# A change to a kernel

A Trainium2 kernel in raw Bass. Each change is traced through the code before it is run; then its result is given, and at the end why.

## The inputs

From the reference program:

~~~python
kernel_name = 'mk_macaron_d1_jaxref_r8_2f255a'
_drawn_inputs = setup_inputs
def setup_inputs(seed: int=0):
    np.random.seed(seed)
    _w = jnp.asarray
    def _L0_attn_setup():
        import jax, jax.numpy as jnp
        import numpy as np
        D_INNER = 256
        D_STATE = 16
        key = jax.random.key(seed)
        k1, k2 = jax.random.split(key)
        B, L = (4, 256)
        x = jax.random.normal(k1, (B, L, D_INNER), dtype=jnp.float32)
        A_init = jnp.arange(1, D_STATE + 1, dtype=jnp.float32)
        A_log = jnp.log(jnp.broadcast_to(A_init[None, :], (D_INNER, D_STATE)))
        D = jnp.ones((D_INNER,), dtype=jnp.float32)
        fan_in = D_INNER
        bound = 1.0 / np.sqrt(fan_in)
        W_xproj = jax.random.uniform(k2, (D_INNER + 2 * D_STATE, D_INNER), minval=-bound, maxval=bound, dtype=jnp.float32)
        return {'x': x, 'A_log': A_log, 'D': D, 'W_xproj': W_xproj}
    _L0_attn_in = _L0_attn_setup()
    def _L0_ffn_setup():
        import jax, jax.numpy as jnp
        import numpy as np
        E, TOPK, H, I, NSH = (8, 2, 256, 640, 2)
        B, S = (2, 128)
        key = jax.random.key(seed)
        ks = jax.random.split(key, 8)
        sc = 0.02
        return {'x': jax.random.normal(ks[0], (B, S, H), dtype=jnp.float32), 'w_router': jax.random.normal(ks[1], (E, H), dtype=jnp.float32), 'wg': jax.random.normal(ks[2], (E, I, H), dtype=jnp.float32) * sc, 'wu': jax.random.normal(ks[3], (E, I, H), dtype=jnp.float32) * sc, 'wd': jax.random.normal(ks[4], (E, H, I), dtype=jnp.float32) * sc, 'sg': jax.random.normal(ks[5], (NSH, I, H), dtype=jnp.float32) * sc, 'su': jax.random.normal(ks[6], (NSH, I, H), dtype=jnp.float32) * sc, 'sd': jax.random.normal(ks[7], (NSH, H, I), dtype=jnp.float32) * sc}
    _L0_ffn_in = _L0_ffn_setup()
    _d = {'L0_attn_x': _L0_attn_in['x'], 'L0_attn_A_log': _L0_attn_in['A_log'], 'L0_attn_D': _L0_attn_in['D'], 'L0_attn_W_xproj': _L0_attn_in['W_xproj'], 'L0_ffn_w_router': _L0_ffn_in['w_router'], 'L0_ffn_wg': _L0_ffn_in['wg'], 'L0_ffn_wu': _L0_ffn_in['wu'], 'L0_ffn_wd': _L0_ffn_in['wd'], 'L0_ffn_sg': _L0_ffn_in['sg'], 'L0_ffn_su': _L0_ffn_in['su'], 'L0_ffn_sd': _L0_ffn_in['sd']}
    _x0 = _d['L0_attn_x']
    _d['L0_attn_x'] = jax.random.normal(jax.random.fold_in(jax.random.key(seed), 1), (4, 256, 256), dtype=_x0.dtype)
    del _x0
    return _d
def setup_inputs(seed=0):
    import zlib
    import numpy as np
    out = dict(_drawn_inputs(seed))
    spreads = {'L0_attn_D': (1.0, 0.2)}
    factors = {'L0_ffn_w_router': 4.585, 'L0_ffn_wg': 3.966, 'L0_ffn_wu': 3.882, 'L0_ffn_wd': 3.939}
    for name, (base, spread) in spreads.items():
        noise = np.random.default_rng([zlib.crc32(name.encode()), seed]).standard_normal(out[name].shape)
        drawn = base * np.exp(spread * noise) if base else spread * noise
        out[name] = jnp.asarray(drawn.astype(out[name].dtype))
    for name, factor in factors.items():
        out[name] = (out[name] * factor).astype(out[name].dtype)
    return out
~~~

## The kernel

This version passes the check below. Parts that the changes do not touch are left out, as marked.

~~~python
import concourse.bass as bass
from concourse import mybir
from contextlib import ExitStack
P = 128
B, L, H = 4, 256, 256
N = 16
E, I, NSH = 8, 640, 2
HALF = 512
TT = HALF // P
KC = H // P
IC = I // P
GU = 2 * I
NE = E + NSH
XE = H + 2 * N
WHOLE = 5
GROUP = 32
# ... lines 17 to 19 left out
FREE0 = STATIC0 + MT * 3 * GROUP
OWN = [g for tile in MIXED for g in tile]
ROOM = [(P if e < WHOLE else 0) + GROUP * OWN.count(e) for e in range(E)]
GROUPS_MAX = 30
OVER_MAX = GROUPS_MAX - MT
ROWS = -(-(FREE0 + GROUPS_MAX * GROUP + P - GROUP) // P) * P
CLEARED = ROWS // P
# ... lines 27 to 33 stand in the diff
SHARED = [[("shared", E + k, t) for t in range(TT)] for k in range(NSH)]
ROUTED = [("whole", e, e) for e in range(WHOLE)] + [("mixed", None, m) for m in range(MT)]
ORDERS = [SHARED[0] + SHARED[1][:2] + ROUTED + SHARED[1][2:],
# ... lines 37 to 39 left out
SEGS = len(ORDERS)
SEG_TILES = len(ORDERS[0])
TILES = SEGS * SEG_TILES
# ... lines 43 to 69 left out
def half_states(first, n, part):
    a = PER_TILE * (n - first) - 1
    a, b = (a, a + 2) if part == 0 else (a + 2, a + PER_TILE)
    if n == first:
        a, b = (0, 0) if part == 0 else (0, 2)
    return range(a, b)
def slot_loads(h, m):
    return h * len(range(m % SLOTS, N, SLOTS)) + m // SLOTS + 1
HALVES = KC * N
PER_TILE = 3
SLOTS = 3
S1, S2, S3 = SEG_TILES, 2 * SEG_TILES, 3 * SEG_TILES
# ... lines 82 to 97 stand in the diff
]
def last_ahead_of_overflow(s):
    last = None
    for step in SCHEDULE:
        if step[0] in ("tiles", "scan"):
            last = step[2] - 1
        elif step[0] == "second":
            last = step[1]
        elif step == ("O", s):
            return last
NORM = {key: k for k, key in enumerate(x[1:] for x in SCHEDULE if x[0] == "N1")}
def build(nc, x_in, alog_in, d_in, wx_in, wr_in, wg_in, wu_in, wd_in, sg_in, su_in, sd_in,
          ident_in, upper_in, keys_in, slots_in, plan_in, out):
    fp32 = mybir.dt.float32
    i32 = mybir.dt.int32
# ... lines 113 to 115 left out
    xg_dram = [nc.dram_tensor(f"xg_rows{s}", [TT * P + ROWS, H], fp32, kind="Internal").ap() for s in range(2)]
    yg_dram = [nc.dram_tensor(f"yg_rows{s}", [ROWS, H], fp32, kind="Internal").ap() for s in range(2)]
    bc_dram = nc.dram_tensor("bc_rows", [2, 2 * N, HALF], fp32, kind="Internal").ap()
    ctx = ExitStack()
    with ctx:
        def sb(name, shape, dt=fp32):
            return ctx.enter_context(nc.sbuf_tensor(name, shape, dt))
        def sem(name):
            return ctx.enter_context(nc.semaphore(name))
        w_gu = sb("w_gu", [P, NE * KC * GU])
        w_dn = sb("w_dn", [P, NE * IC * H])
# ... lines 127 to 133 stand in the diff
        dpar = sb("dpar", [P, KC])
        aneg = sb("aneg", [P, KC * N])
        keys = sb("keys", [P, TT, E])
# ... lines 137 to 143 stand in the diff
        xt = sb("xt", [P, 2, KC, P])
        hb = sb("hb", [P, 2, I])
        ob = sb("ob", [P, 2, H])
# ... lines 147 to 152 left out
        xn = {"P": region[:, 0:1024].rearrange("p (t h) -> p t h", t=TT),
              "A": region[:, 1024:2048].rearrange("p (t h) -> p t h", t=TT)}
        bx = region[:, 1024:2048].rearrange("p (d t) -> p d t", d=KC)
        dt = region[:, 2048:3072].rearrange("p (d t) -> p d t", d=KC)
        dtx = region[:, 3072:4096].rearrange("p (d t) -> p d t", d=KC)
        xnt = sb("xnt", [P, KC, HALF])
# ... lines 159 to 164 stand in the diff
        st = sb("st", [P, TT, 6])
        mv = sb("mv", [P, TT, 2])
# ... lines 167 to 170 left out
        ex = sb("ex", [P, TT, E])
# ... lines 172 to 181 left out
        tf = sb("tf", [P, GROUPS_MAX])
# ... lines 183 to 188 left out
        ps = ctx.enter_context(nc.psum_tensor("ps", [P, 8 * 512], fp32))
# ... lines 190 to 193 left out
        bank6 = ps[:, 6 * 512:7 * 512]
        bank7 = ps[:, 7 * 512:8 * 512]
# ... lines 196 to 209 left out
        s_rows = [sem(f"s_rows{s}") for s in range(SEGS)]
# ... lines 211 to 220 left out
        s_xnt = sem("s_xnt")
        s_lg = sem("s_lg")
        s_neg = sem("s_neg")
        s_ex = sem("s_ex")
# ... lines 225 to 228 left out
        s_sc = [sem(f"s_sc{s}") for s in range(SEGS)]
# ... lines 230 to 236 left out
        s_bcs = sem("s_bcs")
        s_bcd = [sem(f"s_bcd{k}") for k in range(2)]
        s_boot = sem("s_boot")
        s_bcl = [sem(f"s_bcl{k}") for k in range(SLOTS)]
# ... lines 241 to 244 left out
        s_hc = sem("s_hc")
        s_acc = sem("s_acc")
# ... lines 247 to 253 stand in the diff
        s_h = sem("s_h")
        s_tr6 = sem("s_tr6")
# ... lines 256 to 263 left out
        s_odone = sem("s_odone")
        over_sems = ("oxg", "otr", "oxt", "ogu", "otanh", "oa", "oh", "ohp", "oht", "odn", "oev", "oy")
# ... lines 266 to 273 stand in the diff
        block = ctx.enter_context(nc.Block())
        @block.sync
        def _(sp):
            sp.dma_start(xres[:, 0:TT, :], x_in[0:HALF, :].rearrange("(t p) h -> p t h", p=P)).then_inc(s_xin, 16)
            for dst, src in ((ident[:, :], ident_in), (wr[:, :, :], wr_in), (keys[:, :, :], keys_in),
# ... lines 279 to 283 left out
            sp.dma_start(xg_dram[0][TT * P:TT * P + CLEARED * P, :].rearrange("(p a) h -> p a h", p=P),
                         zeros.rearrange("p (a h) -> p a h", a=1).to_broadcast([P, CLEARED, H])
                         ).then_inc(s_clr[0], 16)
            for dst, src in ((aneg[:, :], alog_in), (dpar[:, :], d_in), (wx[:, :, :], wx_in)):
# ... lines 288 to 292 left out
            def load_rows(n):
                q, m, rows = n % 2, index_of(n), xg_dram[segment(n) % 2]
                if kind_of(n) == "mixed":
                    a, b = TT * P + FREE0 + m * GROUP, TT * P + STATIC0 + m * 3 * GROUP
                    sp.dma_start(xg[0:GROUP, q, :], rows[a:a + GROUP, :]).then_inc(s_xg[q], 16)
                    sp.dma_start(xg[GROUP:P, q, :], rows[b:b + 3 * GROUP, :]).then_inc(s_xg[q], 16)
# ... lines 299 to 301 left out
            def store_rows(n):
# ... lines 303 to 306 left out
                if kind_of(n) == "mixed":
                    a, b = FREE0 + m * GROUP, STATIC0 + m * 3 * GROUP
                    sp.dma_start(rows[a:a + GROUP, :], ob[0:GROUP, q, :]).then_inc(s_y[q], 16)
                    sp.dma_start(rows[b:b + 3 * GROUP, :], ob[GROUP:P, q, :]).then_inc(s_y[q], 16)
                else:
                    sp.dma_start(rows[m * P:(m + 1) * P, :], ob[:, q, :]).then_inc(s_y[q], 16)
            def fetch_rows(m):
# ... lines 314 to 316 left out
                if m == first_shared_load(s):
                    sp.wait_ge(s_rows[s], 16)
                if m == first_routed(s):
                    sp.wait_ge(s_sc[s], N_SC)
# ... lines 321 to 323 left out
            def body(n):
                near = n + 4 < TILES and segment(n + 4) == segment(n)
                if near:
                    fetch_rows(n + 4)
                if routed(n):
                    store_rows(n)
                if not near:
                    fetch_rows(n + 4)
            def load_bc(h, m):
                sp.dma_start(bcs[m % SLOTS], bc_dram[h].rearrange("(c m) t -> m c t", c=2)[m:m + 1]
                             .to_broadcast([P, 2, HALF])).then_inc(s_bcl[m % SLOTS], 16)
            def states(first, n, part, h):
                for g in half_states(first, n, part):
                    m = g // KC + SLOTS
                    if g % KC == KC - 1 and m < N:
                        sp.wait_ge(s_hc, HALVES * h + g + 1)
                        load_bc(h, m)
            for step in SCHEDULE:
                kind = step[0]
                if kind == "start":
                    for e in EARLY:
                        load_weights(e)
                elif kind == "tiles":
                    for n in range(step[1], step[2]):
                        body(n)
                elif kind == "second":
                    body(step[1])
                elif kind == "scan":
                    first, last, h = step[1:]
                    sp.wait_ge(s_bcd[h], 16)
# ... lines 354 to 362 stand in the diff
                        body(n)
                        states(first, n, 1, h)
                elif kind == "O":
# ... lines 366 to 368 left out
                    sp.wait_ge(s_sc[s], N_SC)
# ... lines 370 to 372 left out
                    more = sp.value_load(limit[0:1, s:s + 1], min_val=0, max_val=OVER_MAX)
                    with sp.If(more > 0):
                        with sp.Fori(0, OVER_MAX) as i:
                            with sp.If(more > i):
                                sp.dma_start(xg_o, xg_dram[s % 2][bass.ds(i * GROUP + (TT * P + FREE0 + MT * GROUP), P), :]
# ... lines 378 to 388 left out
                elif kind == "C" and step[1] == 3 and step[3] == TT:
                    sp.wait_ge(s_comb, 4 * TT)
                    sp.wait_ge(s_ev, TILES - 1)
                    sp.dma_start(out[HALF:-P, :].rearrange("(t p) h -> p t h", p=P),
                                 xres[:, TT:2 * TT - 1, :]).then_inc(s_fin, 16)
            sp.wait_ge(s_ev, TILES)
# ... lines 395 to 397 left out
        def _(pe):
            held = []
            def banks_free():
                for semaphore, value in held:
# ... lines 402 to 404 left out
            def gate_up_fixed(n, c0, c1):
                p, e, t = n % 2, expert_of(n), index_of(n)
                for c in range(c0, c1):
                    for k in range(KC):
                        x = xt[:, p, k, :] if loaded(n) else xnt[:, k, t * P:(t + 1) * P]
                        last = nc.tensor.matmul(gup(p)[:, c * P:(c + 1) * P], w_gu4[:, e, k, c * P:(c + 1) * P], x,
                                                start=(k == 0), stop=(k == KC - 1))
                return last
            def gate_up_mixed(n, free, c0, c1):
                p = n % 2
                for a in range(c0, c1, 512):
                    b = min(a + 512, c1)
                    for k in range(KC):
                        for j in range(4):
# ... lines 419 to 423 left out
                            last = nc.tensor.matmul(gup(p)[r:r + GROUP, a:b], xt[:, p, k, r:r + GROUP], w,
                                                    start=(k == 0), stop=(k == KC - 1))
                return last
            def gate_up(n, free, c0, c1):
                return gate_up_mixed(n, free, c0 * P, c1 * P) if kind_of(n) == "mixed" else gate_up_fixed(n, c0, c1)
# ... lines 429 to 434 left out
            def down_mixed(n, free):
                p = n % 2
                for c in range(IC):
                    for j in range(4):
                        r = j * GROUP
                        if j == 0:
                            w = w_dn[:, bass.ds(free * (IC * H) + c * H, H)]
                        else:
                            w = w_dn4[:, MIXED[index_of(n)][j - 1], c, :]
                        ins = nc.tensor.matmul(outp(p)[r:r + GROUP, :], hb[:, p, c * P + r:c * P + r + GROUP], w,
                                               start=(c == 0), stop=(c == IC - 1))
                return ins
            def turn_rows(rows, dst):
                for k in range(KC):
                    last = nc.tensor.transpose(dst[:, k * P:(k + 1) * P], rows[:, k * P:(k + 1) * P], ident[:, :])
                return last
            def turn_hidden(h, dst):
                for c in range(IC):
# ... lines 453 to 459 stand in the diff
                if kind_of(n) == "mixed":
# ... lines 461 to 465 left out
            free = {}
            def rows_of(n):
                if n + 2 < TILES and loaded(n + 2):
                    pe.wait_ge(s_xg[n % 2], 16 * moves(n + 2, n % 2, loaded))
                    turn_rows(xg[:, n % 2, :], rows_turned(n % 2)).then_inc(s_tr, 1)
            def rest_of_gate_up(n):
                if n < TILES:
# ... lines 473 to 479 stand in the diff
                    first_use(n + 1, 1)
# ... lines 481 to 491 stand in the diff
                if kind_of(n) == "mixed":
                    pe.wait_ge(s_ht, mixed_upto(n))
                    down_mixed(n, free[n]).then_inc(s_dn, 1)
                else:
                    pe.wait_ge(s_h, n + 1)
                    rows_of(n)
                    down_fixed(n).then_inc(s_dn, 1)
            def body(n):
                first(n)
                second(n)
            def overflow(s):
# ... lines 503 to 505 left out
                more = pe.value_load(limit[0:1, s:s + 1], min_val=0, max_val=OVER_MAX)
# ... lines 507 to 540 left out
            for _ in range(FILL):
                nc.tensor.matmul(gup(0)[:, 0:H], ones[:, :], zeros, start=True, stop=True)
            pe.wait_ge(s_cst, 16 * N_CST)
            for step in SCHEDULE:
                kind = step[0]
                if kind == "T":
                    k = NORM[step[1:]]
                    banks_free()
                    for t in range(TT):
                        pe.wait_ge(s_xn, TT * k + t + 1)
                        for d in range(KC):
                            at = (t // 2 * 4 + d * 2 + t % 2) * P
                            last = nc.tensor.transpose(both_banks[:, at:at + P],
                                                       xn[step[1]][:, t, d * P:(d + 1) * P], ident[:, :])
                        if t % 2 == 1:
                            last.then_inc(s_xnp, 1)
# ... lines 557 to 570 stand in the diff
                    banks_free()
                    flat = both[:, :, :].rearrange("p t e -> p (t e)")
                    nc.tensor.matmul(bank7[:, 0:TT * E], upper[:, :], flat, start=True, stop=True)
                    nc.tensor.matmul(bank7[:, TT * E:2 * TT * E], ones[:, :], flat, start=True,
                                     stop=True).then_inc(s_rk, 1)
                    held[:] = [(s_rkc, s + 1)]
# ... lines 577 to 591 stand in the diff
                            pe.wait_ge(s_bcs, h + 1)
                        for d in range(KC):
                            last = nc.tensor.matmul(both_banks[:, o * HALF:(o + 1) * HALF],
                                                    wx[:, d, o * P:(o + 1) * P], xnt[:, d, :],
                                                    start=(d == 0), stop=(d == KC - 1))
                        last.then_inc(s_dtr, 1)
                    held[:] = [(s_dt, KC * (h + 1))]
                elif kind == "Y":
# ... lines 600 to 602 left out
                    for t in range(TT):
                        for d in range(KC):
                            last = nc.tensor.transpose(both_banks[:, (t * KC + d) * P:(t * KC + d + 1) * P],
                                                       xnt[:, d, t * P:(t + 1) * P], ident[:, :])
                        if t % 2 == 1:
                            last.then_inc(s_yt, 1)
                    held[:] = [(s_yadd, h + 1)]
                elif kind in ("tiles", "scan"):
                    for n in range(step[1], step[2]):
# ... lines 612 to 617 stand in the diff
                    overflow(step[1])
        @block.scalar
        def _(act):
# ... lines 621 to 625 left out
            def tanh(n):
                p = n % 2
                act.wait_ge(s_gate, n + 1)
                nc.scalar.activation(hb[:, p, :], gup(p)[:, 0:I], ACT.Tanh, scale=0.5).then_inc(s_tanh, 1)
            def first(n):
                q = n % 2
                if kind_of(n) == "mixed":
                    act.wait_ge(s_tr6, mixed_upto(n))
                    if n + 2 < TILES:
                        act.wait_ge(s_tr, turned(n + 2))
                    nc.scalar.activation(hb[:, q, :], hidden_turned(q), ACT.Copy).then_inc(s_ht, 1)
                if n + 1 < TILES:
                    if n > 0:
                        act.wait_ge(s_dn, n)
                    tanh(n + 1)
            def second(n):
                q = n % 2
                if n + 2 < TILES and loaded(n + 2):
                    act.wait_ge(s_tr, turned(n + 2))
                    nc.scalar.activation(xt[:, q, :, :].rearrange("p k m -> p (k m)"), rows_turned(q),
                                         ACT.Copy).then_inc(s_xtc, 1)
                if routed(n):
                    act.wait_ge(s_dn, n + 1)
                    before = moves(n - 1, q, routed)
                    if before:
                        act.wait_ge(s_y[q], 16 * before)
                    nc.scalar.activation(ob[:, q, :], outp(q), ACT.Copy).then_inc(s_ev, 1)
# ... lines 653 to 661 stand in the diff
                if n == 9:
                    act.wait_ge(s_zero, 1)
                    clear(xg_dram[1][TT * P:TT * P + CLEARED * P, :], CLEARED, s_clr[1])
# ... lines 665 to 670 stand in the diff
                act.wait_ge(s_pos, s + 1)
                more = act.value_load(limit[0:1, s:s + 1], min_val=0, max_val=OVER_MAX)
# ... lines 673 to 696 left out
            def states(first, n, part, h):
                for g in half_states(first, n, part):
                    m, d = g // KC, g % KC
                    if g == KC:
                        act.wait_ge(s_dtx, KC * (h + 1))
                        for k in range(KC):
                            ins = nc.scalar.activation(xnt[:, k, :], xnt[:, k, :], ACT.Copy, scale=dpar[:, k:k + 1])
# ... lines 704 to 707 left out
                        act.wait_ge(s_hc, HALVES * h + g - KC + 1)
                    bank = state_banks[:, d, :].rearrange("p (b t) -> p b t", b=2)
# ... lines 710 to 715 stand in the diff
                if kind == "T":
                    for b in range(2):
                        act.wait_ge(s_xnp, 2 * NORM[step[1:]] + b + 1)
# ... lines 719 to 739 stand in the diff
                    for n in range(step[1], step[2]):
                        body(n)
                elif kind == "scan":
                    start, last, h = step[1:]
                    for n in range(start, last):
                        states(start, n, 0, h)
                        body(n)
# ... lines 747 to 754 stand in the diff
        def _(pool):
            nc.gpsimd.memset(mhalf[:, :], -0.5).then_inc(s_ones, 1)
            pool.wait_ge(s_ones, 2)
            for step in SCHEDULE:
                kind = step[0]
                if kind == "N1":
                    pool.wait_ge(s_var, NORM[step[1:]] + 1)
                    nc.gpsimd.tensor_tensor(rs[:, :], ve[:, :], mhalf[:, :], ALU.pow).then_inc(s_pow, 1)
                elif kind == "N2":
                    if step[1] == "P" and first_shared_load(step[2]) is not None:
                        s = step[2]
                        pool.wait_ge(s_xn, TT * (NORM["P", s] + 1))
                        if s >= 2:
                            pool.wait_ge(s_tr, turned((s - 1) * SEG_TILES - 1))
                        pool.dma_start(xg_dram[s % 2][0:HALF, :].rearrange("(t p) h -> p t h", p=P),
                                       xn["P"]).then_inc(s_rows[s], 16)
                elif kind == "S":
                    s, part = step[1:]
                    if part == 1:
                        pool.wait_ge(s_sc[s], N_SC // 2)
# ... lines 775 to 780 left out
                    for t in range(part * (TT // 2), (part + 1) * (TT // 2)):
                        for j in range(2):
                            nc.gpsimd.indirect_dma_start(
                                out=xg_dram[s % 2],
                                out_offset=bass.IndirectOffsetOnAxis(ap=pos[:, s, j, t:t + 1], axis=0),
                                in_=xn["P"][:, t, :], in_offset=None).then_inc(s_sc[s], 16)
                elif kind == "G":
# ... lines 788 to 791 left out
                    if s == 2:
                        pool.wait_ge(s_sc[3], N_SC)
# ... lines 794 to 797 left out
                    for t in range(TT):
                        for j in range(2):
                            nc.gpsimd.indirect_dma_start(
                                out=gat[:, t, j, :], out_offset=None, in_=yg_dram[s % 2],
                                in_offset=bass.IndirectOffsetOnAxis(ap=ypos[:, s, j, t:t + 1], axis=0)
                                ).then_inc(s_gat[t], 16)
                        if t == TT // 2 - 1:
                            for u in range(TT // 2):
                                pool.wait_ge(s_gat[u], 2 * 16 * (s + 1))
# ... lines 807 to 813 stand in the diff
                        m, d = g // KC, g % KC
                        pool.wait_ge(s_bcl[m % SLOTS], 16 * slot_loads(h, m))
                        if m > 0:
                            pool.wait_ge(s_scan, HALVES * h + g - KC + 1)
                        nc.gpsimd.tensor_tensor(bx[:, d, :], dtx[:, d, :], bcs[m % SLOTS][:, 0, :],
                                                ALU.mult).then_inc(s_bx, 1)
# ... lines 820 to 822 left out
                    for g in range(HALVES):
# ... lines 824 to 830 left out
                        nc.gpsimd.tensor_tensor(xnt[:, d, :], xnt[:, d, :], hh[:, d, :], ALU.add).then_inc(s_acc, 1)
        @block.vector
        def _(dve):
# ... lines 834 to 842 left out
            def hidden(n):
# ... lines 844 to 846 left out
                nc.vector.scalar_tensor_tensor(out=h, in0=h, scalar=1.0, in1=gup(p)[:, 0:I],
                                               op0=ALU.add, op1=ALU.mult).then_inc(s_a, 1)
                dve.wait_ge(s_a, n + 1)
                dve.wait_ge(s_up, n + 1)
                nc.vector.tensor_tensor(h, h, gup(p)[:, I:GU], ALU.mult).then_inc(s_h, 1)
            def first(n):
                if n + 1 < TILES:
                    hidden(n + 1)
            def second(n):
                q = n % 2
                if not routed(n):
                    x = xres[:, segment(n) % 2 * TT + index_of(n), :]
                    dve.wait_ge(s_dn, n + 1)
                    nc.vector.scalar_tensor_tensor(out=x, in0=outp(q), scalar=0.25, in1=x,
                                                   op0=ALU.mult, op1=ALU.add).then_inc(s_ev, 1)
            def body(n):
                first(n)
                second(n)
            def overflow(s):
# ... lines 866 to 868 left out
                with dve.If(more > 0):
                    with dve.Fori(0, OVER_MAX) as i:
                        with dve.If(more > i):
                            dve.wait_ge(o["otanh"], i + 1)
                            nc.vector.scalar_tensor_tensor(out=hb_o, in0=hb_o, scalar=1.0, in1=gup(q)[:, 0:I],
                                                           op0=ALU.add, op1=ALU.mult).then_inc(o["oa"], 1)
                            dve.wait_ge(o["oa"], i + 1)
                            nc.vector.tensor_tensor(hb_o, hb_o, gup(q)[:, I:GU], ALU.mult).then_inc(o["oh"], 1)
# ... lines 877 to 881 left out
            def states(those, h):
                for g in those:
# ... lines 884 to 886 left out
                    nc.vector.tensor_tensor_scan(state_banks[:, d, :], state_banks[:, d, :], bx[:, d, :], 0.0,
                                                 ALU.mult, ALU.add).then_inc(s_scan, 1)
# ... lines 889 to 891 left out
                    nc.vector.tensor_tensor(hh[:, d, :], state_banks[:, d, :], bcs[m % SLOTS][:, 1, :],
                                            ALU.mult).then_inc(s_hc, 1)
# ... lines 894 to 903 left out
            def norm(k, kind, half):
                src = xres[:, half * TT:(half + 1) * TT, :]
                dve.wait_ge(s_pow, k + 1)
                link(nc.vector.tensor_tensor(rt[:, :], rs[:, :], rs[:, :], ALU.mult))
                link(nc.vector.tensor_tensor(rt[:, :], rt[:, :], ve[:, :], ALU.mult))
                link(nc.vector.tensor_scalar(rt[:, :], rt[:, :], -0.5, 1.5, ALU.mult, ALU.add))
                link(nc.vector.tensor_tensor(rt[:, :], rt[:, :], rs[:, :], ALU.mult))
                if kind == "P" and half == 1 and k == NORM["P", 1]:
                    dve.wait_ge(s_rows[0], 16)
                    dve.wait_ge(s_sc[0], N_SC)
# ... lines 914 to 924 stand in the diff
                for top, one in ((m1, one1), (m2, one2)):
                    link(nc.vector.tensor_reduce(top[:, :], sc[:, :, :], AX.X, ALU.max))
                    link(nc.vector.tensor_tensor(eq[:, :, :], sc[:, :, :], over_e(top[:, :]), ALU.is_equal))
                    link(nc.vector.tensor_tensor(eq[:, :, :], eq[:, :, :], keys[:, :, :], ALU.mult))
                    link(nc.vector.tensor_reduce(kk[:, :], eq[:, :, :], AX.X, ALU.max))
                    link(nc.vector.tensor_tensor(one[:, :, :], keys[:, :, :], over_e(kk[:, :]), ALU.is_equal))
                    if one is one1:
                        link(nc.vector.scalar_tensor_tensor(out=sc[:, :, :], in0=one[:, :, :], scalar=-2.0,
                                                            in1=sc[:, :, :], op0=ALU.mult, op1=ALU.add))
                nc.vector.tensor_tensor(both[:, :, :], one1[:, :, :], one2[:, :, :], ALU.add).then_inc(s_oh, 1)
                link(nc.vector.tensor_tensor(kk[:, :], m1[:, :], m2[:, :], ALU.add))
                link(nc.vector.reciprocal(kk[:, :], kk[:, :]))
                link(nc.vector.tensor_scalar(kk[:, :], kk[:, :], 0.25, None, ALU.mult))
                nc.vector.tensor_tensor(wgt[:, s, 0, :], m1[:, :], kk[:, :], ALU.mult)
                link(nc.vector.tensor_tensor(wgt[:, s, 1, :], m2[:, :], kk[:, :], ALU.mult))
            def route_rows(s):
                dve.wait_ge(s_rk, s + 1)
                nc.vector.tensor_copy(eq[:, :, :].rearrange("p t e -> p (t e)"), bank7[:, 0:TT * E])
                nc.vector.tensor_copy(tot[:, :, :].rearrange("p t e -> p (t e)"),
                                      bank7[:, TT * E:2 * TT * E]).then_inc(s_rkc, 1)
# ... lines 945 to 958 left out
                nc.vector.scalar_tensor_tensor(out=sc[:, :, :], in0=eq[:, :, :], scalar=P - 0.5,
                                               in1=over_t(step_on), op0=ALU.is_gt, op1=ALU.mult)
                link(nc.vector.tensor_tensor(both[:, :, :], eq[:, :, :], over_t(room), ALU.is_ge))
                link(nc.vector.tensor_tensor(both[:, :, :], both[:, :, :], over_t(ebase[:, :]), ALU.mult))
# ... lines 963 to 965 left out
                nc.vector.tensor_tensor(one1[:, :, :], one1[:, :, :], eq[:, :, :], ALU.mult)
                link(nc.vector.tensor_tensor(one2[:, :, :], one2[:, :, :], eq[:, :, :], ALU.mult))
# ... lines 968 to 973 left out
                link(nc.vector.tensor_tensor(
                    over, slots[:, :].rearrange("p (j a) -> p j a", a=1).to_broadcast([P, GROUPS_MAX, E]),
# ... lines 976 to 982 stand in the diff
                for t in range(t0, t1):
                    dve.wait_ge(s_gat[t], 2 * 16 * (s + 1))
                    for j in range(2):
                        ins = nc.vector.scalar_tensor_tensor(out=x[:, t, :], in0=gat[:, t, j, :],
                                                             scalar=wgt[:, s, j, t:t + 1], in1=x[:, t, :],
                                                             op0=ALU.mult, op1=ALU.add)
# ... lines 989 to 1006 left out
            for step in SCHEDULE:
                kind = step[0]
                if kind == "N1":
                    if step[1:] == ("P", 1):
                        dve.wait_ge(s_xin2, 16)
                    if step[1] == "A":
                        dve.wait_ge(s_ev, (step[2] + 1) * SEG_TILES)
                    variance(NORM[step[1:]], step[1], step[2] % 2)
# ... lines 1015 to 1021 stand in the diff
                        dve.wait_ge(s_alog, 1)
# ... lines 1023 to 1028 stand in the diff
                    combine(*step[1:])
# ... lines 1030 to 1036 stand in the diff
                                                       in1=dt[:, d, :], op0=ALU.max, op1=ALU.add).then_inc(s_dt, 1)
                        dve.wait_ge(s_dt, KC * h + d + 1)
                        dve.wait_ge(s_xnt, 2 * (NORM["A", h] + 1))
                        nc.vector.tensor_tensor(dtx[:, d, :], dt[:, d, :], xnt[:, d, :], ALU.mult).then_inc(s_dtx, 1)
# ... lines 1041 to 1048 left out
                elif kind == "tiles":
                    for n in range(step[1], step[2]):
                        body(n)
                    done = step[2]
                elif kind == "scan":
                    start, last, h = step[1:]
                    for n in range(start, last):
# ... lines 1056 to 1059 left out
                        body(n)
                        states(behind, h)
# ... lines 1062 to 1067 stand in the diff
                elif kind == "O":
                    overflow(step[1])
def kernel(L0_attn_x, L0_attn_A_log, L0_attn_D, L0_attn_W_xproj, L0_ffn_w_router, L0_ffn_wg, L0_ffn_wu,
           L0_ffn_wd, L0_ffn_sg, L0_ffn_su, L0_ffn_sd):
    import numpy as np
    import concourse.bacc as bacc
    from concourse.bass_utils import run_bass_kernel_spmd
    def split_in(w):
        w = np.swapaxes(np.asarray(w), -1, -2)
        w = w.reshape(w.shape[:-2] + (w.shape[-2] // P, P, w.shape[-1]))
        return np.swapaxes(w, -3, -2)
    expert_key = np.broadcast_to(np.arange(E, 0, -1, dtype=np.float32), (P, TT, E))
    slot = np.broadcast_to(np.arange(GROUPS_MAX, dtype=np.float32), (P, GROUPS_MAX))
    room_groups = [r // GROUP for r in ROOM]
    plan = np.concatenate([np.asarray(v, np.float32).ravel() for v in (ROOM, BASE, STEP, OVER, room_groups)])
    plan = np.broadcast_to(plan, (P, plan.size))
    ins = {
# ... lines 1085 to 1091 stand in the diff
        "upper": np.triu(np.ones((P, P), np.float32), 1),
        "keys": expert_key, "slots": slot, "plan": plan,
    }
    ins = {k: np.ascontiguousarray(v) for k, v in ins.items()}
    nc = bacc.Bacc("TRN2", target_bir_lowering=False, num_devices=1)
    args = [nc.dram_tensor("in_" + k, v.shape, mybir.dt.from_np(v.dtype), kind="ExternalInput").ap() for k, v in ins.items()]
    out = nc.dram_tensor("out", (B * L, H), mybir.dt.float32, kind="ExternalOutput").ap()
    build(nc, *args, out)
    got = run_bass_kernel_spmd(nc, [{"in_" + k: v for k, v in ins.items()}], core_ids=[0])
    return np.asarray(got.results[0]["out"]).reshape(B, L, H)
~~~

## The check

Each version is built for the chip and then run in the instruction-level simulator with its race detector on. The run must end, and the outputs must be finite and agree with the reference within bounds. A version can fail by a data race, a semaphore race, a deadlock, NaN or inf, wrong values, a read of memory that it has not written, or a refusal by the build. The simulator fills memory that was never written with NaN and refuses most reads of bytes that still belong to an earlier tile. The race detector takes semaphore waits and drains, with what follows from them, as order. Queue order serves between TensorE's matmuls and transposes, except in the row-tile case below; on another engine it does not order a compute instruction's write after an earlier compute instruction's read, whatever the distance. It also counts as data races, when nothing orders them, two engines on one PSUM bank and 32-partition quadrant, reads included; two matmuls from different row tiles of one tiling mode into one bank and quadrant; and two Pool instructions in which different Q7 cores both read or both write the same 16 partitions, the cores being counted from each operand's start partition. A wait on an engine's compute instruction covers its earlier compute instructions. Most reads of SBUF or PSUM bytes last written under another tensor's name are refused, padding included.

## Change 1, to the kernel above

~~~diff
--- before.py
+++ after.py
@@ -27,7 +27,7 @@
 OVER_ROW = FREE0 + MT * GROUP
 OVER_CLEARED = (ROWS - OVER_ROW) // P
 STEPS = 16
-FILL = 15
+FILL = 12
 BASE = [P * e if e < WHOLE else STATIC0 + GROUP * OWN.index(e) for e in range(E)]
 STEP = [STATIC0 + GROUP * OWN.index(e) - P - P * e if e < WHOLE and e in OWN else 0 for e in range(E)]
 OVER = [FREE0 - ROOM[e] - BASE[e] - STEP[e] for e in range(E)]
@@ -82,16 +82,16 @@
 SCHEDULE = [
     ("N1", "P", 0), ("N2", "P", 0), ("T", "P", 0), ("R1", 0), ("start",), ("R2", 0), ("S", 0, 0), ("S", 0, 1),
     ("tiles", 0, 6), ("N1", "P", 1), ("N2", "P", 1), ("tiles", 6, 8), ("T", "P", 1), ("tiles", 8, 9), ("R1", 1),
-    ("tiles", 9, 10), ("R2", 1), ("S", 1, 0), ("S", 1, 1), ("tiles", 10, S1 - 2), ("O", 0), ("G", 0),
+    ("scored", 9, 1), ("second", 9), ("R2", 1), ("S", 1, 0), ("S", 1, 1), ("tiles", 10, S1 - 2), ("O", 0), ("G", 0),
     ("tiles", S1 - 2, S1 - 1), ("C", 0, 0, 2), ("tiles", S1 - 1, S1), ("C", 0, 2, 3), ("first", S1), ("C", 0, 3, TT),
     ("N1", "A", 0), ("second", S1), ("N2", "A", 0), ("first", S1 + 1), ("T", "A", 0), ("second", S1 + 1), ("X1", 0),
     ("scan", S1 + 2, S1 + 13, 0), ("first", S1 + 13), ("Y", 0), ("N1", "P", 2), ("N2", "P", 2), ("second", S1 + 13),
     ("O", 1), ("G", 1), ("first", S1 + 14), ("T", "P", 2), ("second", S1 + 14), ("R1", 2),
-    ("tiles", S1 + 15, S1 + 16), ("R2", 2), ("S", 2, 0), ("tiles", S2 - 1, S2), ("C", 1, 0, TT), ("N1", "A", 1),
+    ("scored", S1 + 15, 2), ("second", S1 + 15), ("R2", 2), ("S", 2, 0), ("tiles", S2 - 1, S2), ("C", 1, 0, TT), ("N1", "A", 1),
     ("S", 2, 1), ("tiles", S2, S2 + 1), ("N2", "A", 1), ("first", S2 + 1), ("T", "A", 1), ("second", S2 + 1), ("X1", 1),
     ("scan", S2 + 2, S2 + 13, 1), ("first", S2 + 13), ("Y", 1), ("N1", "P", 3), ("N2", "P", 3), ("second", S2 + 13),
     ("first", S2 + 14), ("T", "P", 3), ("second", S2 + 14), ("O", 2), ("R1", 3),
-    ("tiles", S2 + 15, S2 + 16), ("R2", 3), ("S", 3, 0), ("S", 3, 1), ("G", 2),
+    ("scored", S2 + 15, 3), ("second", S2 + 15), ("R2", 3), ("S", 3, 0), ("S", 3, 1), ("G", 2),
     ("tiles", S2 + 16, S3 + 6), ("C", 2, 0, TT), ("tiles", S3 + 6, S3 + 13), ("O", 3), ("G", 3),
     ("tiles", S3 + 13, TILES - 2), ("C", 3, 0, 2), ("first", TILES - 2), ("C", 3, 2, TT), ("second", TILES - 2),
     ("tiles", TILES - 1, TILES),
@@ -127,7 +127,7 @@
         w_gu4 = w_gu[:, :].rearrange("p (e k i) -> p e k i", e=NE, k=KC)
         w_dn4 = w_dn[:, :].rearrange("p (e c h) -> p e c h", e=NE, c=IC)
         wx = sb("wx", [P, KC, XE])
-        wr = sb("wr", [P, KC, E])
+        wr = sb("wr", [P, KC, GROUP])
         ident = sb("ident", [P, P])
         upper = sb("upper", [P, P])
         ones = sb("ones", [P, P])
@@ -137,7 +137,7 @@
         slots = sb("slots", [P, GROUPS_MAX])
         plan = sb("plan", [P, 5 * E])
         room, base, step_on, over_on, room_groups = (plan[:, k * E:(k + 1) * E] for k in range(5))
-        table = sb("table", [1, SEGS * GROUPS_MAX], i32)
+        table = sb("table", [1, 2 * GROUPS_MAX], i32)
         limit = sb("limit", [1, SEGS], i32)
         xres = sb("xres", [P, 2 * TT, H])
         xg = sb("xg", [P, 2, H])
@@ -159,6 +159,7 @@
         hh = sb("hh", [P, KC, HALF])
         bcb = sb("bcb", [P, 2, 2, HALF])
         bcs = [bcb[:, 0, :, :], bcb[:, 1, :, :], region[:, 0:1024].rearrange("p (c t) -> p c t", c=2)]
+        turned_logits = hh[:, 1, 0:P]
         zeros = bcb[:, 0, 0, 0:H]
         over = hh[:, 0, 0:GROUPS_MAX * E].rearrange("p (j e) -> p j e", e=E)
         needs = hh[:, 0, GROUPS_MAX * E:(GROUPS_MAX + STEPS) * E].rearrange("p (e c) -> p e c", c=STEPS)
@@ -247,7 +248,7 @@
         s_yt = sem("s_yt")
         s_yadd = sem("s_yadd")
         s_xg = [sem(f"s_xg{k}") for k in range(2)]
-        s_xt0c = sem("s_xt0c")
+        s_lgc = sem("s_lgc")
         s_gate = sem("s_gate")
         s_up = sem("s_up")
         s_tanh = sem("s_tanh")
@@ -266,8 +267,8 @@
         s_o = [{name: sem(f"s_{name}{s}") for name in over_sems} for s in range(SEGS)]
         N_CST = 6
         N_SC = 2 * TT * 16
-        EARLY = (E + 1, 0, 1)
-        LATE = {3: (2,), 4: (3, 4), 5: (5,), 6: (6,), 7: (7,)}
+        EARLY = (E + 1, 0)
+        LATE = {3: (1, 2), 4: (3, 4), 5: (5,), 6: (6,), 7: (7,)}
         def weights_of(e):
             g, u, d, k = (wg_in, wu_in, wd_in, e) if e < E else (sg_in, su_in, sd_in, e - E)
             return ((w_gu4[:, e, :, 0:I], g[k]), (w_gu4[:, e, :, I:GU], u[k]), (w_dn4[:, e, :, :], d[k]))
@@ -354,9 +355,10 @@
                     for s in range(2):
                         sp.wait_ge(s_clr[s], 16)
                     sp.wait_ge(s_clr[2], 32)
-                    sp.wait_ge(s_rows[1 + h], 16)
-                    sp.wait_ge(s_sc[1 + h], N_SC)
                     for m in range(SLOTS):
+                        if m == SLOTS - 1:
+                            sp.wait_ge(s_rows[1 + h], 16)
+                            sp.wait_ge(s_sc[1 + h], N_SC)
                         load_bc(h, m)
                     for n in range(first, last):
                         states(first, n, 0, h)
@@ -453,7 +455,7 @@
                     ins = nc.tensor.transpose(dst[:, c * P:(c + 1) * P], h[:, c * P:(c + 1) * P], ident[:, :])
                 return ins
             def free_expert(s, group):
-                return pe.value_load(table[0:1, bass.ds(s * GROUPS_MAX + group, 1)], min_val=0, max_val=E - 1)
+                return pe.value_load(table[0:1, bass.ds(s % 2 * GROUPS_MAX + group, 1)], min_val=0, max_val=E - 1)
             def first_use(n, k):
                 if n >= SEG_TILES:
                     return
@@ -473,7 +475,11 @@
                     if n > 1:
                         pe.wait_ge(s_ev, n - 1)
                     gate_up(n, free[n], 8, 2 * IC).then_inc(s_up, 1)
-            def first(n):
+            def turn_logits(s):
+                pe.wait_ge(s_lgc, s + 1)
+                nc.tensor.transpose(bank6[:, P:2 * P], turned_logits, ident[:, :]).then_inc(s_lg, 1)
+                held[:] = [(s_neg, s + 1)]
+            def first(n, router=None):
                 q = n % 2
                 if n + 1 < TILES:
                     first_use(n + 1, 0)
@@ -481,11 +487,15 @@
                     if loaded(n + 1):
                         pe.wait_ge(s_xtc, turned(n + 1))
                     free[n + 1] = free_expert(segment(n + 1), index_of(n + 1)) if kind_of(n + 1) == "mixed" else None
-                    gate_up(n + 1, free[n + 1], 0, 8).then_inc(s_gate, 1)
+                    gate_up(n + 1, free[n + 1], 0, 4)
+                if router is not None:
+                    turn_logits(router)
                 if kind_of(n) == "mixed":
                     pe.wait_ge(s_h, n + 1)
                     turn_hidden(hb[:, q, :], hidden_turned(q)).then_inc(s_tr6, 1)
                     rows_of(n)
+                if n + 1 < TILES:
+                    gate_up(n + 1, free[n + 1], 4, 8).then_inc(s_gate, 1)
                 rest_of_gate_up(n + 1)
             def second(n):
                 first_use(n, 2)
@@ -557,14 +567,13 @@
                     held[:] = [(s_xnt, 2 * (k + 1))]
                 elif kind == "R1":
                     s = step[1]
-                    for t in range(TT):
-                        if t % 2 == 0:
-                            pe.wait_ge(s_xnt, 2 * NORM["P", s] + t // 2 + 1)
-                        for d in range(KC):
-                            last = nc.tensor.matmul(bank6[:, t * E:(t + 1) * E], xnt[:, d, t * P:(t + 1) * P],
-                                                    wr[:, d, :], start=(d == 0), stop=(d == KC - 1))
+                    pe.wait_ge(s_xnt, 2 * (NORM["P", s] + 1))
+                    for d in range(KC):
+                        for t in range(TT):
+                            last = nc.tensor.matmul(bank6[t * GROUP:(t + 1) * GROUP, 0:P], wr[:, d, :],
+                                                    xnt[:, d, t * P:(t + 1) * P], start=(d == 0), stop=(d == KC - 1))
                     last.then_inc(s_lg, 1)
-                    held[:] = [(s_neg, s + 1)]
+                    held[:] = []
                 elif kind == "R2":
                     s = step[1]
                     pe.wait_ge(s_oh, s + 1)
@@ -577,15 +586,18 @@
                 elif kind == "start":
                     weights_in(E, 0)
                     weights_in(E, 1)
-                    gate_up(0, None, 0, 8).then_inc(s_gate, 1)
+                    gate_up(0, None, 0, 4)
+                    turn_logits(0)
+                    gate_up(0, None, 4, 8).then_inc(s_gate, 1)
                     gate_up(0, None, 8, 2 * IC).then_inc(s_up, 1)
                 elif kind == "X1":
                     h = step[1]
                     pe.wait_ge(s_xnt, 2 * (NORM["A", h] + 1))
                     banks_free()
                     for d in range(KC):
-                        last = nc.tensor.matmul(bank7[0:2 * N, :], wx[:, d, H:XE], xnt[:, d, :],
-                                                start=(d == 0), stop=(d == KC - 1))
+                        for t in range(TT):
+                            last = nc.tensor.matmul(bank7[t * 2 * N:(t + 1) * 2 * N, 0:P], wx[:, d, H:XE],
+                                                    xnt[:, d, t * P:(t + 1) * P], start=(d == 0), stop=(d == KC - 1))
                     last.then_inc(s_bcp, 1)
                     for o in range(KC):
                         if o == KC - 1:
@@ -612,6 +624,8 @@
                         body(n)
                 elif kind == "first":
                     first(step[1])
+                elif kind == "scored":
+                    first(step[1], step[2])
                 elif kind == "second":
                     second(step[1])
                 elif kind == "O":
@@ -653,9 +667,7 @@
             def clear(dst, count, done):
                 act.dma_start(dst.rearrange("(p a) h -> p a h", p=P),
                               zeros.rearrange("p (a h) -> p a h", a=1).to_broadcast([P, count, H])).then_inc(done, 16)
-            def body(n):
-                first(n)
-                second(n)
+            def send_late(n):
                 for e in LATE.get(n, ()):
                     for k, (dst, src) in enumerate(weights_of(e)):
                         act.dma_start(dst, src).then_inc(s_w[e][k], 16)
@@ -665,6 +677,10 @@
                 if n == 10:
                     for k in range(2):
                         clear(yg_dram[k][OVER_ROW:, :], OVER_CLEARED, s_clr[2])
+            def body(n):
+                first(n)
+                second(n)
+                send_late(n)
             def overflow(s):
                 o = s_o[s]
                 q = last_ahead_of_overflow(s) % 2
@@ -710,6 +726,9 @@
                     nc.scalar.activation(bank[:, :, 0:1], pre[:, 0, 0:2].rearrange("p (b t) -> p b t", t=1), ACT.Copy)
                     nc.scalar.activation(bank[:, :, 1:L], dt[:, d, :].rearrange("p (b t) -> p b t", b=2)[:, :, 1:L],
                                          ACT.Exp, scale=aneg[:, d * N + m:d * N + m + 1]).then_inc(s_ab, 1)
+            def exponentials(s):
+                act.wait_ge(s_neg, s + 1)
+                nc.scalar.activation(ex[:, :, :], ex[:, :, :], ACT.Exp).then_inc(s_ex, 1)
             nc.scalar.preload_act_table_set("exp_and_others")
             for step in SCHEDULE:
                 kind = step[0]
@@ -719,21 +738,19 @@
                         ins = nc.scalar.activation(xnt[:, :, b * 2 * P:(b + 1) * 2 * P],
                                                    state_banks[:, b, :].rearrange("p (d t) -> p d t", d=KC), ACT.Copy)
                         ins.then_inc(s_xnt, 1)
-                elif kind == "R1":
-                    act.wait_ge(s_neg, step[1] + 1)
-                    nc.scalar.activation(ex[:, :, :], ex[:, :, :], ACT.Exp).then_inc(s_ex, 1)
                 elif kind == "start":
+                    exponentials(0)
                     tanh(0)
                 elif kind == "R2" and step[1] == 1:
                     act.wait_ge(s_par, 48)
                     nc.scalar.activation(aneg[:, :], aneg[:, :], ACT.Exp).then_inc(s_alog, 1)
                 elif kind == "X1":
                     h = step[1]
+                    nc.scalar.preload_act_table_set("natural_log_exp_and_others")
                     for d in range(KC):
                         act.wait_ge(s_dtr, KC * h + d + 1)
                         link(nc.scalar.activation(dt[:, d, :], state_banks[:, d, :], ACT.Abs))
                         link(nc.scalar.activation(dt[:, d, :], dt[:, d, :], ACT.Exp, scale=-1.0))
-                    for d in range(KC):
                         nc.scalar.activation(dt[:, d, :], dt[:, d, :], ACT.Ln, bias=1.0).then_inc(s_lnp, 1)
                     nc.scalar.preload_act_table_set("exp_and_others")
                 elif kind == "tiles":
@@ -747,8 +764,12 @@
                         states(start, n, 1, h)
                 elif kind == "first":
                     first(step[1])
+                elif kind == "scored":
+                    exponentials(step[2])
+                    first(step[1])
                 elif kind == "second":
                     second(step[1])
+                    send_late(step[1])
                 elif kind == "O":
                     overflow(step[1])
         @block.gpsimd
@@ -807,7 +828,8 @@
                 elif kind == "X1":
                     h = step[1]
                     pool.wait_ge(s_bcs, h + 1)
-                    pool.dma_start(bc_dram[h], hh[0:2 * N, 0, :]).then_inc(s_bcd[h], 16)
+                    pool.dma_start(bc_dram[h].rearrange("n (t l) -> t n l", t=TT),
+                                   hh[:, 0, 0:P]).then_inc(s_bcd[h], 16)
                 elif kind == "scan":
                     h = step[3]
                     def input_of(g):
@@ -914,11 +936,14 @@
                 for t in range(TT):
                     nc.vector.tensor_scalar(xn[kind][:, t, :], src[:, t, :], mv[:, t, 0:1], rt[:, t:t + 1],
                                                   ALU.subtract, ALU.mult).then_inc(s_xn, 1)
+            def copy_logits(s):
+                dve.wait_ge(s_lg, 2 * s + 1)
+                nc.vector.tensor_copy(turned_logits, bank6[:, 0:P]).then_inc(s_lgc, 1)
             def route_scores(s):
                 dve.wait_ge(s_cst, 16 * N_CST)
-                dve.wait_ge(s_lg, s + 1)
-                nc.vector.tensor_scalar(ex[:, :, :].rearrange("p t e -> p (t e)"), bank6[:, 0:TT * E], -1.0, 88.0,
-                                        ALU.mult, ALU.min).then_inc(s_neg, 1)
+                dve.wait_ge(s_lg, 2 * s + 2)
+                logits = bank6[:, P:2 * P].rearrange("p (t e) -> p t e", t=TT)
+                nc.vector.tensor_scalar(ex[:, :, :], logits[:, :, 0:E], -1.0, 88.0, ALU.mult, ALU.min).then_inc(s_neg, 1)
                 dve.wait_ge(s_ex, s + 1)
                 link(nc.vector.tensor_scalar(sc[:, :, :], ex[:, :, :], 1.0, None, ALU.add))
                 link(nc.vector.reciprocal(sc[:, :, :], sc[:, :, :]))
@@ -976,7 +1001,7 @@
                     over_t(cum[:, :], GROUPS_MAX), ALU.is_ge))
                 link(nc.vector.tensor_reduce(tf[:, :], over, AX.X, ALU.add))
                 nc.vector.tensor_scalar(limit[0:1, s:s + 1], cum[0:1, E - 1:E], float(-MT), 0.0, ALU.add, ALU.max)
-                nc.vector.tensor_scalar(table[0:1, s * GROUPS_MAX:(s + 1) * GROUPS_MAX], tf[0:1, :],
+                nc.vector.tensor_scalar(table[0:1, s % 2 * GROUPS_MAX:(s % 2 + 1) * GROUPS_MAX], tf[0:1, :],
                                         float(E - 1), None, ALU.min).then_inc(s_pos, 1)
             def combine(s, t0, t1):
                 x = xres[:, s % 2 * TT:(s % 2 + 1) * TT, :]
@@ -1015,7 +1040,7 @@
                 elif kind == "N2":
                     norm(NORM[step[1:]], step[1], step[2] % 2)
                 elif kind == "R1":
-                    route_scores(step[1])
+                    copy_logits(step[1])
                 elif kind == "R2":
                     route_rows(step[1])
                     if step[1] == 1:
@@ -1023,6 +1048,7 @@
                         nc.vector.tensor_scalar(aneg[:, :], aneg[:, :], -1.0, None, ALU.mult).then_inc(s_aneg, 1)
                         dve.wait_ge(s_aneg, 1)
                 elif kind == "start":
+                    route_scores(0)
                     hidden(0)
                 elif kind == "C":
                     dve.wait_ge(s_ev, done)
@@ -1030,7 +1056,7 @@
                 elif kind == "X1":
                     h = step[1]
                     dve.wait_ge(s_bcp, h + 1)
-                    nc.vector.tensor_copy(hh[0:2 * N, 0, :], bank7[0:2 * N, :]).then_inc(s_bcs, 1)
+                    nc.vector.tensor_copy(hh[:, 0, 0:P], bank7[:, 0:P]).then_inc(s_bcs, 1)
                     for d in range(KC):
                         dve.wait_ge(s_lnp, KC * h + d + 1)
                         nc.vector.scalar_tensor_tensor(out=dt[:, d, :], in0=state_banks[:, d, :], scalar=0.0,
@@ -1062,6 +1088,9 @@
                     done = last
                 elif kind == "first":
                     first(step[1])
+                elif kind == "scored":
+                    route_scores(step[2])
+                    first(step[1])
                 elif kind == "second":
                     second(step[1])
                     done = step[1] + 1
@@ -1085,7 +1114,7 @@
         "x": np.asarray(L0_attn_x).reshape(B * L, H),
         "alog": np.swapaxes(np.asarray(L0_attn_A_log).reshape(KC, P, N), 0, 1).reshape(P, KC * N),
         "d": np.asarray(L0_attn_D).reshape(KC, P).T,
-        "wx": split_in(L0_attn_W_xproj), "wr": split_in(L0_ffn_w_router),
+        "wx": split_in(L0_attn_W_xproj), "wr": np.pad(split_in(L0_ffn_w_router), ((0, 0), (0, 0), (0, GROUP - E))),
         "wg": split_in(L0_ffn_wg), "wu": split_in(L0_ffn_wu), "wd": split_in(L0_ffn_wd),
         "sg": split_in(L0_ffn_sg), "su": split_in(L0_ffn_su), "sd": split_in(L0_ffn_sd),
         "ident": np.eye(P, dtype=np.float32),
~~~

### Trace

1. The hunks in order.
   - `FILL` 15 to 12: the warm-up matmuls.
   - `SCHEDULE`: three tile entries become `("scored", n, s), ("second", n)` for n = 9, S1+15, S2+15.
   - `wr` grows to [P, 2, 32]. `table` shrinks to [1, 60].
   - `turned_logits = hh[:, 1, 0:P]` is new. `s_xt0c` becomes `s_lgc`.
   - Expert 1 moves from `EARLY` to `LATE[3]`.
   - SP scan: the waits on `s_rows` and `s_sc` move to just before m = 2.
   - PE: `free_expert` uses `s % 2`, `turn_logits` is new, and the gate is split 0..4 and 4..8. R1 writes 32-row slices of bank6, and X1 writes 32-row slices of bank7.
   - ACT: `send_late` and `exponentials` are split out, and the X1 loop is merged with another table preload.
   - Pool: the `bc_dram` store has a new pattern.
   - DVE: `copy_logits`, a new `route_scores`, and the X1 copy.
   - Host: `wr` is padded with zeros.

2. Space. `wr` goes from 64 to 256 bytes per partition. `table` goes from 480 to 240. The net is 48 bytes less, and one semaphore replaces another.

3. Schedule. n = 9 was ("tiles", 9, 10). SP has no "scored" branch, and "second" runs `body(9)`, so the fetch and store order stays. Is the clear at n == 9 lost on ACT? No: "second" now calls `send_late(step[1])`. The other "second" steps have n of at least S1 = 17, above every `LATE` key and above 10. `last_ahead_of_overflow` already handles "second".

4. R1 arithmetic. For d = 0 and 1, t = 0..3: output bank6[32t:32t+32, 0:128], stationary `wr[:, d, :]` (32 columns), moving 128 tokens. Does `start` at (0, t=1) clear the bits of t=0? The Trainium skill's PSUM page makes the zero region bank × written quadrants, and each t owns one quadrant. The two contributions of a quadrant are d=0 start and d=1 add, so the sum is right. Contraction is over all 128 rows, so these are column tiles of one row span, which may share a bank. Mixed tiles already write fp32 at 32-row offsets.

5. Logit handshake, s = 0. R1 raises `s_lg` to 1. DVE waits for 2*0+1 = 1, copies all 128 partitions of bank6, all written by the four t, and raises `s_lgc` to 1. PE waits for 1, transposes into bank6[:, 128:256], and `s_lg` is 2. DVE waits for 2 and raises `s_neg`. For s = 3 the values are 7, 4, 8, 4. PE and DVE never hold bank6 together: the DVE read ends before `s_lgc`, and the transpose ends before `s_lg` 2s+2. `held` is empty after R1, but "start" or "scored" follows immediately, and `turn_logits` sets `[(s_neg, s + 1)]` before R2 calls `banks_free`. R1 itself waits for both `s_xnt` halves, so ACT has finished reading banks 6 and 7.
   Layout: row 32t+e becomes column 32t+e. `"p (t e) -> p t e"` with t=4 gives e=32, and `[:, :, 0:E]` picks [P, 4, 8], the shape of `ex`. The matrix reader uses `ident`, covered by `pe.wait_ge(s_cst, ...)`.

6. `hh[:, 1, 0:P]`. Who else holds those bytes? `over` and `needs` take hh[:, 0, 0:368]. The scan writes hh[:, 1] on DVE, and Pool reads it in the `s_acc` adds. R1(2) comes after Y(0), where PE transposes the accumulated `xnt`; its wait lines are left out, but `s_yt` and `s_yadd` tie DVE's add to it. Under that chain the Pool reads are over before `copy_logits(2)`. For s = 1 the last reader is PE's transpose, and DVE waited for `s_lg` 2. The next scan's write of hh[:, 1] follows DVE's own wait for 2s+2. The tensor name is the same throughout.

7. Can "scored" deadlock? At n = 9 PE does gate 0..4 of tile 10, then waits for `s_lgc` 2, which DVE reaches after `second(8)`, needing `s_dn` 9 from PE's `second(8)`, already issued. ACT waits for `s_neg` 2 before `tanh(10)`. DVE waits for `s_ex` 2, then `hidden(10)`. PE before `turn_logits` needs only `s_xtc` from ACT's earlier `second` and weights. A mixed tile n needs `s_h` n+1, raised in DVE's `first(n-1)`. No cycle. In "start", ACT does `exponentials(0)` before `tanh(0)`, and PE's transpose precedes gate 4..8: also none.

8. Gate split. A mixed call gets columns 0..512 and then 512..1024, the same pieces as before. The gate is 640 columns, so the increment must follow the second piece, and it does: `gate_up(n + 1, free[n + 1], 4, 8).then_inc(s_gate, 1)`. Could the second piece, now after `turn_hidden` and `rows_of`, overwrite their outputs? Formerly it held live gate values while those transposes ran, so they cannot lie in it. Its old readers were already waited for before piece one; moving it later needs no new wait. `first_use(n + 1, 1)` still stands ahead.

9. `table`. R2(2) writes columns 0..29 over segment 0's. The last PE reads of these are O(0), after tile 14, and R2(2) waits for `s_rk` 3, a PE matmul issued later, so covered. R2(3) overwrites segment 1's, last read in O(1). Segment 2's half is untouched by it, and O(2) precedes anyway.

10. Expert 1. The first use is tile 7 (four shared, two shared, whole 0, whole 1). PE asks in `first(6)`. ACT sends after `second(3)`, for which it needs PE work only up to the gate of tile 4. The increments on `s_w[1]` remain three DMAs, from one sender.

11. SP scan. m=0 and m=1 load `bcb`, m=2 loads region[:, 0:1024], which is xn["P"]. The moved waits guard the row store and scatters reading xn["P"], and they still precede m=2. `zeros` lies in `bcb`, guarded by the `s_clr` waits above. Readers of `bcb` from the previous scan are ordered by `s_bcd[h]`, through `s_bcs` on DVE, which has passed Y.

12. X1. bank7[32t.., 0:128], quadrant by quadrant, with d outer: the same accumulation as R1. DVE copies it to hh[:, 0, 0:128], and PE waits for `s_bcs` before writing bank7 again at o = 1. The store: partition 32t+n, column l. `bc_dram[h].rearrange("n (t l) -> t n l")` walks t, n, l in the same flat order, so row n column 128t+l is right. Its shape is [4, 32, 128] against [128, 128] on the SBUF side, with 16384 elements each; SBUF dim 0 steps one partition, so the partition rule holds. Whether the builder accepts unequal shapes of equal count is not stated. The Trainium skill's DMA page speaks of the two sides' dims being split differently for DRAM copies, so this lowers plausibly. It stays an open risk.

13. X1 on ACT. Abs, Exp, Ln per d, with `link` on the first two. `s_lnp` for d=0 now precedes ACT's read of bank7 (d=1), while DVE reads bank6: different banks. ACT's bank6 read (Abs) ended before. PE's write of bank7 at o=1 is closed by `s_dtr`. The table set holding both exp and ln is loaded, and "exp_and_others" comes back before the scan and tanh; the ScalarE page lists abs as filler in every set.

14. `FILL` and padding. Fewer dummy matmuls change no value. The zero columns 8..31 give finite logits that `route_scores` does not read. The padded array is [P, 2, 32], equal to `wr`.

15. Weighing. No value, order or bank fault was found. The riskiest new access is `turned_logits` in `hh`, closed by `dve.wait_ge(s_lg, 2 * s + 2)` on one side and the Y chain on the other. The remaining doubt is the unequal shapes of the `bc_dram` store at build. The forecast is a pass.

Verdict before the run: it passes the check (chance of passing: 84 in 100).

### Result

The version passed the check. It also gave the right result on a Trainium2 chip.

## Why change 1 passed

A near version deadlocked:

~~~text
DeadlockException: Deadlock detected!
simulate(): machine quiescent with 24 timeline(s) still parked — deadlock:
  The program has branches, so an instruction said to be still to come may never run.
  Core 0: PL is stuck at I-5975 (EventSemaphore, just before kernel.py:801): s_clr1 (Sem136) is 0 and must be >= 16. Nothing found on this core adds to it.
  Core 0: ACT is stuck at I-5185 (Activation, kernel.py:659): s_tr (Sem198) is 11 and must be >= 12. PE I-1739 (Matmult, kernel.py:451) would add 1, but comes 6 instructions after I-1732, where PE is stuck; 38 more instructions would add to it.
[cut]
~~~

From that version to this one:

~~~diff
--- before.py
+++ after.py
@@ -668,7 +668,5 @@
                 act.dma_start(dst.rearrange("(p a) h -> p a h", p=P),
                               zeros.rearrange("p (a h) -> p a h", a=1).to_broadcast([P, count, H])).then_inc(done, 16)
-            def body(n):
-                first(n)
-                second(n)
+            def send_late(n):
                 for e in LATE.get(n, ()):
                     for k, (dst, src) in enumerate(weights_of(e)):
@@ -680,4 +678,8 @@
                     for k in range(2):
                         clear(yg_dram[k][OVER_ROW:, :], OVER_CLEARED, s_clr[2])
+            def body(n):
+                first(n)
+                second(n)
+                send_late(n)
             def overflow(s):
                 o = s_o[s]
@@ -768,4 +770,5 @@
                 elif kind == "second":
                     second(step[1])
+                    send_late(step[1])
                 elif kind == "O":
                     overflow(step[1])
~~~

Tile 9 used to run on ACT through ("tiles", 9, 10), that is through `body`. The change turns it into ("scored", 9, 1) and ("second", 9), which bypass `body`. On ACT `body` also issued the late weight loads and, under `if n == 9:`, `clear(xg_dram[1]..., CLEARED, s_clr[1])`, the only printed source of `s_clr[1]`.

The passing version moves that tail into `send_late`, and the "second" branch calls `send_late(step[1])`, so the clear is still issued once.

The near version lacks that call. Its message ties directly: PL waits for s_clr1 to be at least 16, it is 0, and "Nothing found on this core adds to it". The wait itself is in left-out lines. ACT, parked on s_tr 11 of 12 because PE is stuck earlier, is likely downstream.

The other side effects were safe either way: the `LATE` keys are 3 to 7, and n = 10 stays in ("tiles", 10, S1 - 2). The later "second" steps have n of 17 or more, so the added call does nothing there.

The deciding rule comes from the code and the message: every wait that is executed for a value above 0 needs an increment that is really issued.

The trace in hindsight. The forecast was right. Step 3 decided it: it asked whether the clear at n == 9 was lost and closed on `send_late(step[1])`. Step 7 is false in one detail: "DVE reaches after `second(8)`, needing `s_dn` 9". Tile 8 is a whole, routed tile (6 to 10 are), and DVE's `second` waits on `s_dn` only under `if not routed(n)`; its conclusion of no cycle stands. Step 12's doubt about unequal shapes in the `bc_dram` store is settled: the build accepted them, and the chip result was right. Steps 6, 8, 11 and 13 rest partly on left-out lines: the Y chain, the bank of `hidden_turned`, the waits behind the `bcb` readers and the definition of `state_banks`.

To carry over. When a schedule entry is split into other step kinds, list on each engine every side effect of the old path, one-off DMAs keyed to a tile number included, and check that the new path still issues each increment waited for.
